# A change to a kernel

A Trainium2 kernel in raw Bass. Each change is traced through the code before it is run; then its result is given, and at the end why.

## The inputs

From the reference program:

~~~python
kernel_name = 'mk_xattn_ffn_d1_seqx_r4_57e658'
~~~

The reference program's inputs, by name, type and shape:

~~~text
x: float32 [4, 512, 256]
ctx_1024: float32 [4, 1601, 256]
L0_xattn_Wq: float32 [256, 256]
L0_xattn_bq: float32 [256]
L0_xattn_Wk: float32 [256, 256]
L0_xattn_bk: float32 [256]
L0_xattn_Wv: float32 [256, 256]
L0_xattn_bv: float32 [256]
L0_xattn_Wo: float32 [256, 256]
L0_xattn_bo: float32 [256]
L0_ffn_gate_w: float32 [8, 256]
L0_ffn_w_up: float32 [8, 768, 256]
L0_ffn_w_down: float32 [8, 256, 384]
L0_ffn_sg_gate: float32 [384, 256]
L0_ffn_sg_up: float32 [384, 256]
L0_ffn_sg_down: float32 [256, 384]
~~~

## The kernel

This version passes the check below. Parts that the changes do not touch are left out, as marked.

~~~python
from contextlib import ExitStack
import concourse.bass as bass
from concourse import mybir
P = 128
F32 = mybir.dt.float32
F32R = mybir.dt.float32r
BF16 = mybir.dt.bfloat16
I32 = mybir.dt.int32
ALU = mybir.AluOpType
ACT = mybir.ActivationFunctionType
AX = mybir.AxisListType
NUM_HEADS = 16
# ... lines 13 to 15 left out
DMA = 16
def build(nc, x, ctxT, wqT, bq, wkT, bk, wvT, bv, woT, bo, gwT, wupT, wdnT, sgT, suT, sdT, out):
    B, S, D = x.shape
    H = NUM_HEADS
    DK = D // H
    HG = P // 32
    NG = H // HG
    HH = P // DK
    C = D // P
    QT = S // P
    N = B * S
    T = N // P
    E = gwT.shape[1]
    HALF = sgT.shape[1]
# ... lines 30 to 34 left out
    NJ = TOP_K * T
    NCOL = 2
    NX = 4
    WHO = 2 * TOP_K
    SUM_OF = [t % 2 for t in range(NT)]
    SUMS = [[SUM_OF[:t].count(i) for t in range(NT + 1)] for i in range(2)]
    SCALE = float(DK) ** -0.5
# ... lines 42 to 47 stand in the diff
            return ctx.enter_context(nc.sbuf_tensor(name, shape, dt))
        def sem(name):
            return ctx.enter_context(nc.semaphore(name))
        xn_d = nc.dram_tensor("normed_rows", (N + P, D + WHO), F32, kind="Internal").ap()
        acc = [nc.dram_tensor(f"sum_rows{i}", (N + P, D), F32, kind="Internal").ap() for i in range(2)]
        A = ctx.enter_context(nc.psum_tensor("set_a", [P, 4, 512], F32))
        Bk = ctx.enter_context(nc.psum_tensor("set_b", [P, 4, 512], F32))
        pv_bank = Bk[:, 3, :]
        xs_all = sb("x_res", [P, T, D])
        with nc.sbuf_tensor("w_down", [P, M, E * D], F32) as wdn:
            pass
        wdn_lo = sb("w_down_lo", [P, M, E * D], F32R)
        wsg = sb("w_sg", [P, C, HALF])
        wsu = sb("w_su", [P, C, HALF])
        wsd = sb("w_sd", [P, M, D])
# ... lines 63 to 75 left out
        mean = sb("mean", [P, T])
        rstd = sb("rstd", [P, T])
# ... lines 78 to 114 left out
        qstack = part(2 * HH * S // 2).bitcast(BF16).rearrange("p (a h n) -> p a h n", a=2, h=HH)
        kstack = part(2 * HH * S // 2).bitcast(BF16).rearrange("p (a h n) -> p a h n", a=2, h=HH)
        val = part(2 * S).rearrange("p (a n) -> p a n", a=2)
        rem = part(2 * S).rearrange("p (a n) -> p a n", a=2)
        parts = part(2 * 3 * S // 2).bitcast(BF16).rearrange("p (a i n) -> p a i n", a=2, i=3)
# ... lines 120 to 122 left out
        mrows = part(S // 2).bitcast(BF16)
        vaug = part(QT * H * 32).rearrange("p (k h w) -> p k h w", k=QT, h=H)
# ... lines 125 to 133 left out
        bo_bc = part(D)
# ... lines 135 to 137 left out
        zeros = part(D + WHO)
        xs = [attn, attnT.rearrange("p c (k d) -> p (c k) d", d=D)]
# ... lines 140 to 180 left out
        ld_k, ld_q, ld_ctx, ld_v, ld_o, ld_cv, ld_moe, ld_up = (sem(n) for n in
            ("ld_k", "ld_q", "ld_ctx", "ld_v", "ld_o", "ld_cv", "ld_moe", "ld_up"))
        consts, pads, fills, pad_rows = sem("consts"), sem("pads"), sem("fills"), sem("pad_rows")
        xn_stored, acc_zeroed = sem("xn_stored"), sem("acc_zeroed")
        st_done, ln_step, std_ready, xs_ready = sem("st_done"), sem("ln_step"), sem("std_ready"), sem("xs_ready")
        mean_done = sem("mean_done")
        val_ready, part1_ready, rem_ready, part2_ready, parts_ready = (sem(n) for n in
            ("val_ready", "part1_ready", "rem_ready", "part2_ready", "parts_ready"))
        rows_in = [sem(f"rows_in{g}") for g in range(NG)]
        mpart_step, mparts_ready, max_in = (sem(n) for n in
            ("mpart_step", "mparts_ready", "max_in"))
        bo_added = sem("bo_added")
        pv_full, pv_free = sem("pv_full"), sem("pv_free")
        a_full, a_free, b_full, b_free = sem("a_full"), sem("a_free"), sem("b_full"), sem("b_free")
# ... lines 195 to 212 left out
        def heads_in_pair(k):
            return max(2, min(HG, 1024 // ((k + 1) * P)) & ~1)
        def heads_in_bank(k):
            return 1 if k < 2 else min(HG, 512 // (S - k * P))
        R_JOBS = [(k, h, heads_in_pair(k)) for k in range(QT - 1, -1, -1) for h in range(0, HG, heads_in_pair(k))]
        A_GRP = len(R_JOBS)
        A_PRO = 3 + 2 * A_GRP
        A_PER = NG * A_GRP + 2 + 2 + 1 + 1
        A_ALL = A_PRO + B * A_PER - 2 * A_GRP - 3
        S_JOBS = [(k, h, heads_in_bank(k)) for k in range(QT) for h in range(0, HG, heads_in_bank(k))]
        S_N = len(S_JOBS)
        B_SLOT = S_N + 1
        SLOT = [("R", 0), ("PV", 0), ("R", 1), ("PV", 1), ("R", 2),
                ("S", 0), ("R", 3), ("S", 1), ("R", 4), ("S", 2), ("S", 3), ("R", 5), ("S", 4), ("S", 5),
                ("S", 6), ("S", 7), ("PV", 2), ("PV", 3), ("S", 8), ("MAX", 0), ("S", 9), ("S", 10)]
        LOGITS_IN = [A[:, 0, :], A[:, 1, :], pv_bank, A[:, 0, :]]
        assert A_ALL % 2 == 0
        MAX_AT = 9
        assert [n for kind, n in SLOT if kind == "R"] == list(range(A_GRP))
# ... lines 232 to 238 stand in the diff
        B_LAST = B_ATT + B * B_PER - B_SLOT - 1 - NA
        B_LN2 = [B_LAST, B_LAST + C, B_LAST + 2 * C + NA, B_LAST + 3 * C + NA]
        assert B == 4
        assert A_PER % 2 == 0 and B_PER % 3 == 0 and B_SLOT % 3 == 0
        def bank(par):
            return Bk[:, (par - B) % 3, :]
# ... lines 245 to 251 left out
        def down_piece(w, i):
            return w[:, i // 2, i % 2 * E * D // 2:(i % 2 + 1) * E * D // 2]
        block = ctx.enter_context(nc.Block())
        @block.sync
        def _(sp):
            x_t = x.rearrange("b (k p) d -> b p k d", p=P)
            def load_x(b):
                sp.dma_start(xs_all[:, b * QT:(b + 1) * QT, :], x_t[b]).then_inc(ld_x[b], DMA)
            def load_ctx(b, done):
                sp.dma_start(cT[:, :, b * S:(b + 1) * S],
                             ctxT[b].rearrange("(c p) n -> p c n", p=P)[:, :, 0:S]).then_inc(done, DMA)
            load_x(0)
            sp.dma_start(wk, wkT.rearrange("(c p) n -> p c n", p=P)).then_inc(ld_k, DMA)
            load_ctx(0, ld_k)
# ... lines 266 to 297 stand in the diff
                n_b = B_ATT + b * B_PER
                if not final:
                    sp.wait_ge(a_full, A_PRO + b * A_PER - 1)
                    sp.dma_start(cV, ctxT[bass.ds(b + 1, 1)].rearrange("o (c p) n -> p (o c) n", p=P)[:, :, 0:S]
# ... lines 302 to 313 stand in the diff
                        sp.dma_start(rows[0:N].rearrange("(t p) d -> p t d", p=P),
                                     zeros[:, 0:D].rearrange("p (o d) -> p o d", o=1).to_broadcast([P, T, D])
# ... lines 316 to 330 stand in the diff
            def rows_of(dram, b):
                return dram[b * S:(b + 1) * S, 0:D].rearrange("(k p) d -> p k d", p=P)
            for b in range(B - 1):
                sp.wait_ge(xs_ready, B + b + 1)
                sp.dma_start(rows_of(xn_d, b), xn2[:, b * QT:(b + 1) * QT, :]).then_inc(xn_stored, DMA)
            sp.wait_ge(a_free, A_ALL)
            sp.wait_ge(pad_rows, DMA)
            sp.wait_ge(acc_zeroed, 2 * DMA)
            for c in range(C):
                sp.dma_start(wup[:, c, :], wupT[c * P:(c + 1) * P]).then_inc(ld_up, DMA)
            sp.wait_ge(who_ready, TOP_K)
            sp.dma_start(xn_d[0:N, D:D + WHO].rearrange("(t p) i -> p t i", p=P), who).then_inc(who_stored, DMA)
            sp.wait_ge(e_up, NT)
            for i in (1, 0):
                sp.wait_ge(added[i], DMA * SUMS[i][NT])
                for b in range(B):
                    sp.dma_start(y_sum[i][:, b * QT:(b + 1) * QT, :], rows_of(acc[i], b)).then_inc(y_in[i][b], DMA)
            sp.wait_ge(stored, DMA * 2 * B)
        @block.gpsimd
        def _(pool):
# ... lines 351 to 359 left out
            pool.wait_ge(pads, 5)
            g.affine_select(out=identb[:], in_=identb[:], compare_op=ALU.not_equal, fill=1.0, base=0,
                            pattern=[[-1, P]], channel_multiplier=1).then_inc(consts, 1)
            g.affine_select(out=maskb[:], in_=maskb[:], compare_op=ALU.is_ge, fill=MASKED, base=0,
                            pattern=[[-1, P]], channel_multiplier=1).then_inc(consts, 1)
# ... lines 365 to 381 stand in the diff
            def remainders(u):
                for a in range(2):
                    pool_turn(part1_ready, 2 * u + a + 1)
                    g.tensor_tensor(rem[:, a, :], val[:, a, :], parts[:, a, 0, :], ALU.subtract).then_inc(rem_ready, 1)
            def part3(u):
                for a in range(2):
                    pool_turn(part2_ready, 2 * u + a + 1)
                    g.tensor_tensor(parts[:, a, 2, :], rem[:, a, :], parts[:, a, 1, :],
                                    ALU.subtract).then_inc(parts_ready, 1)
            def mask_group(n, last=False, split=None):
                if split is not None:
                    remainders(split)
                for k in range(QT):
                    if k == 2 and split is not None:
                        part3(split)
                    jobs = sum(job[0] <= k for job in S_JOBS)
                    pool_turn(b_free, n + jobs + (1 if jobs > MAX_AT and not last else 0))
# ... lines 399 to 410 stand in the diff
            g.iota(io8, [[0, T], [1, E]], base=E, channel_multiplier=0,
                   allow_small_or_imprecise_dtypes=True).then_inc(rconsts, 1)
            g.iota(k128, [[0, E], [P, T]], base=0, channel_multiplier=0,
                   allow_small_or_imprecise_dtypes=True).then_inc(rconsts, 1)
            g.iota(tio, [[1, NT], [0, E]], base=0, channel_multiplier=0,
# ... lines 416 to 420 left out
            def count(dst, pattern, base, per_partition):
                g.iota(dst, pattern, base=base, channel_multiplier=per_partition,
                       allow_small_or_imprecise_dtypes=True).then_inc(rconsts, 1)
            count(io_slot, [[1, P]], 0, 0)
            count(io_tile, [[1, NT]], 0, 0)
            count(row_of, [[0, TOP_K], [P, T]], -N, 0)
            count(io_p, [[0, 1]], 0, 1)
            count(io_np, [[0, 1]], N, 1)
# ... lines 429 to 433 left out
            def rows_in_tile(t):
                g.indirect_dma_start(e_x[:, t % NX, :], None, xn_d,
                                     bass.IndirectOffsetOnAxis(token_of[:, t:t + 1], 0)).then_inc(e_in[t % NX], DMA)
            def add_rows(t):
# ... lines 438 to 441 left out
                g.indirect_dma_start(acc[i], bass.IndirectOffsetOnAxis(token_of[:, t:t + 1], 0),
                                     e_y[:, t % 2, :], None, compute_op=ALU.add).then_inc(added[i], DMA)
# ... lines 444 to 454 left out
        def _(pe):
            mm, tr = nc.tensor.matmul, nc.tensor.transpose
            def ln_transposes(b):
                pe.wait_ge(xs_ready, b + 1)
                for c in range(C):
                    for j in range(QT):
                        last = tr(Bk[:, 2 * LN_PAIR[b] + c, j * P:(j + 1) * P],
                                  xs[b % 2][:, j, c * P:(c + 1) * P], ident[:])
                last.then_inc(b_full, 1)
            def rowmax_scores(g, j, n, par):
                pe.wait_ge(a_free, n - 1)
                k, h0, heads = R_JOBS[j]
                w = (k + 1) * P
                in_bank = heads // 2 if k else HG
                for i in range(heads):
                    h = g % 2 * HG + h0 + i
                    dst = pair(A, par)[:, i // in_bank, i % in_bank * w:(i % in_bank + 1) * w]
# ... lines 472 to 474 left out
                last.then_inc(a_full, 1)
            def maxima(n, par, g_count, first=False):
                pe.wait_ge(mparts_ready, g_count)
                if not first:
                    pe.wait_ge(b_free, n - 2)
                for k in range(QT):
                    last = mm(bank(par)[0:3 * HG, k * P:(k + 1) * P],
                              mparts[:, k].rearrange("p i h -> p (i h)"), identb[:], start=True, stop=True)
                last.then_inc(b_full, 1)
            def scoresT(g, j, n, par):
                pe.wait_ge(b_free, n - 2)
                k, h0, heads = S_JOBS[j]
# ... lines 487 to 491 left out
                last.then_inc(b_full, 1)
            def probs_v(g, count, k):
                if k == 0:
                    pe.wait_ge(pv_free, count)
                pe.wait_ge(p_masked, count * QT + k + 1)
                for h in range(HG):
                    last = mm(pv_bank[32 * h:32 * h + 32, k * P:S], vaug[:, k, HG * g + h, :],
# ... lines 499 to 501 left out
            def project_v(n, par, b, src=cV, tiles=range(QT)):
                if tiles[0] == 0:
                    pe.wait_ge(a_free, n - 1)
                    if src is cV:
                        pe.wait_ge(ld_cv, DMA * b)
                for k in tiles:
                    for c in range(C):
                        last = mm(pair(A, par)[:, k // 2, (k % 2) * D:(k % 2 + 1) * D],
                                  src[:, c, k * P:(k + 1) * P], wv[:, c, :], start=c == 0, stop=c == C - 1)
                if tiles[-1] == QT - 1:
                    last.then_inc(a_full, 1)
            def project(par, a, half, b):
                w, src = ((wq, xnT), (wk, cT))[a]
                for c in range(C):
# ... lines 516 to 543 stand in the diff
                     pv=True):
                at = 0
                if projection:
                    projection(*rows)
                    at = 1
                if wait_rows:
                    pe.wait_ge(*wait_rows)
                for kind, j in SLOT:
                    if kind == "R" and rows:
                        rowmax_scores((g + 1) % NG, j, rows[0] + at + j, rows[1] + at + j)
                    elif kind == "PV" and pv:
                        probs_v((g - 1) % NG, count - 1, j)
                    elif kind == "S":
                        if j == 0:
                            pe.wait_ge(max_in, DMA * (count + 1))
                        skip = 1 if rows and j >= MAX_AT else 0
                        scoresT(g, j, n_b + j + skip, par_b + j + skip)
                    elif kind == "MAX" and rows:
                        maxima(n_b + MAX_AT, par_b + MAX_AT, count + 2)
            pe.wait_ge(b_free, B_GRP0)
            slot(0, 0, B_GRP0, B_GRP0, (3 + A_GRP, 3 + A_GRP), wait_rows=(rows_in[1], DMA * 12), pv=False)
            pe.wait_ge(a_free, A_PRO)
            def ln2_transposes(b):
                pe.wait_ge(xs_ready, B + b + 1)
                for c in range(C):
                    n = B_LN2[b] + c
                    pe.wait_ge(b_free, n - 2)
                    for j in range(QT):
                        last = tr(bank(n)[:, j * P:(j + 1) * P], xn2[:, b * QT + j, c * P:(c + 1) * P], ident[:])
                    last.then_inc(b_full, 1)
            def logits(b):
# ... lines 575 to 578 left out
                pe.wait_ge(b_free, B_LN2[b] + C)
# ... lines 580 to 589 left out
            def batch(b, final):
                n_a, par_a = A_PRO + b * A_PER, A_PRO
                n_b, par_b = B_ATT + b * B_PER, B_ATT
                count = b * NG
                def next_half(half):
                    def projection(n, par):
                        pe.wait_ge(a_free, n - 1)
                        project(par, 0, half, b + 1)
                        project(par, 1, half, b + 1).then_inc(a_full, 1)
                    return None if final else projection
                for g in range(1, NG):
                    wait_rows = ((rows_in[g + 1], DMA * 12 * (b + 1)) if g + 1 < NG else
                                 (rows_in[0], DMA * 12 * (b + 2)) if not final else None)
                    projection = next_half(g // 2) if g != 2 else None
                    rows = None if final and g == 3 else (n_a, par_a)
                    slot(g, count + g, n_b, par_b, rows, projection, wait_rows)
                    if rows is not None:
                        jobs = A_GRP + (projection is not None)
                        n_a, par_a = n_a + jobs, par_a + jobs
                        n_b, par_b = n_b + 1, par_b + 1
                    n_b, par_b = n_b + S_N, par_b + S_N
                if final:
# ... lines 612 to 614 left out
                    n_b, par_b = n_b + C, par_b + C
                else:
                    slot(0, count + NG, n_b, par_b, (n_a, par_a), wait_rows=(rows_in[1], DMA * 12 * (b + 2)))
                    n_a, par_a = n_a + A_GRP, par_a + A_GRP
                    n_b, par_b = n_b + B_SLOT, par_b + B_SLOT
                pe.wait_ge(pv_free, count + NG)
                for i in range(2):
# ... lines 622 to 626 left out
                    last.then_inc(a_full, 1)
# ... lines 628 to 630 left out
                else:
                    ln2_transposes(1)
                    n_b, par_b = n_b + C, par_b + C
                pe.wait_ge(a_free, n_a)
                for tiles in A_TILES:
                    pe.wait_ge(b_free, n_b - 2)
# ... lines 637 to 639 left out
                    last.then_inc(b_full, 1)
                    n_b, par_b = n_b + 1, par_b + 1
# ... lines 642 to 647 left out
                pe.wait_ge(b_free, n_b)
# ... lines 649 to 652 left out
                last.then_inc(a_full, 1)
# ... lines 654 to 717 left out
            def up(t, a, e):
                pe.wait_ge(e_xTr, t + 1)
                for i in range(2):
                    for c in range(C):
                        cols = bass.ds(e * (2 * HALF) + i * HALF, HALF)
                        dst = A[:, 2 * a + i, 0:HALF]
# ... lines 724 to 734 left out
            def down(t, a, e):
# ... lines 736 to 738 left out
                dst = Bk[:, 2, 0:D]
# ... lines 740 to 750 left out
            first = [expert(t) for t in range(3)]
# ... lines 752 to 786 left out
        def _(act):
            copy = lambda o, i: nc.scalar.activation(o, i, ACT.Copy)
# ... lines 789 to 792 left out
            def part1(u, n, moved=None):
                if moved is not None:
                    groups, count = moved
                    for g in groups:
                        act.wait_ge(rows_in[g], DMA * 12 * count)
                for a in range(2):
                    act.wait_ge(*((val_ready, u + 1), (a_free, n + 1))[a])
                    copy(parts[:, a, 0, :], val[:, a, :]).then_inc(part1_ready, 1)
            def part2(u):
                for a in range(2):
                    act.wait_ge(rem_ready, 2 * u + a + 1)
                    copy(parts[:, a, 1, :], rem[:, a, :]).then_inc(part2_ready, 1)
# ... lines 805 to 829 stand in the diff
                                         ACT.Exp).then_inc(b_free, 1)
                    n, par = n + 1, par + 1
                    if split is not None and (k, h + heads) == (1, HG):
                        part2(split)
                    if j in down:
                        down_hi(down[j])
                return n, par
            def ln2_copies(b):
                for c in range(C):
                    n = B_LN2[b] + c
                    act.wait_ge(b_full, n + 1)
                    copy(xn2T[:, c, b * S:(b + 1) * S], bank(n)).then_inc(b_free, 1)
            def p_v(g, count):
                act.wait_ge(pv_full, count + 1)
                copy(oT[:, g, :], pv_bank).then_inc(pv_free, 1)
            def batch(b, final):
                n, par = B_ATT + b * B_PER, B_ATT
                n_a = A_PRO + b * A_PER
                count = b * NG
                for g in range(1, NG):
                    u = None
# ... lines 851 to 857 stand in the diff
                    p_v(NG - 1, count + NG - 1)
                    ln2_copies(0)
# ... lines 860 to 876 stand in the diff
            def logits_copy(b):
                act.wait_ge(lt_full, b + 1)
                copy(lgT[b], LOGITS_IN[b][0:E, :]).then_inc(lt_read, 1)
            ln2_copies(2)
            logits_copy(0)
            logits_copy(1)
            deviations(3, T - QT, T)
            logits_copy(2)
            act.wait_ge(xs_ready, 2 * B)
            nc.scalar.dma_start(xn_d[(B - 1) * S:N, 0:D].rearrange("(k p) d -> p k d", p=P),
                                xn2[:, (B - 1) * QT:T, :]).then_inc(xn_stored, DMA)
# ... lines 888 to 895 left out
            def hi_parts(pieces):
                for i in pieces:
                    copy(piece(wup_hi, i), piece(wup, i)).then_inc(up_hi, 1)
# ... lines 899 to 920 left out
            def hidden_t(t, a):
                act.wait_ge(e_ht, t + 1)
                copy(e_hT_hi[:, a], Bk[:, 1, 0:M * P].rearrange("p (c n) -> p c n", c=M)).then_inc(e_hThi, 1)
# ... lines 924 to 947 left out
            for c in range(2 * B):
# ... lines 949 to 953 left out
                nc.scalar.dma_start(o_t[:, two, :], xs_all[:, two, :]).then_inc(stored, DMA)
        @block.vector
        def _(dve):
            v = nc.vector
            def moments(i, lo, hi, seen):
                me, mo, qe, qo = (stats[:, lo:hi, k] for k in (1, 4, 2, 5))
                mean_, a, c = mean[:, lo:hi], st_a[:, lo:hi], st_c[:, lo:hi]
                dve.wait_ge(st_done, seen)
                v.tensor_tensor(mean_, me, mo, ALU.add).then_inc(ln_step, 1)
                v.tensor_tensor(c, qe, qo, ALU.add).then_inc(ln_step, 1)
                v.tensor_tensor(a, me, mo, ALU.subtract).then_inc(ln_step, 1)
                dve.wait_ge(ln_step, 5 * i + 3)
                v.scalar_tensor_tensor(out=a, in0=a, scalar=0.25, in1=a, op0=ALU.mult,
                                       op1=ALU.mult).then_inc(ln_step, 1)
                v.tensor_scalar(mean_, mean_, 0.5, None, ALU.mult).then_inc(mean_done, 1)
                v.tensor_scalar(c, c, 1.0 / D, EPS, ALU.mult, ALU.add).then_inc(mean_done, 1)
                dve.wait_ge(ln_step, 5 * i + 4)
                dve.wait_ge(mean_done, 3 * i + 2)
                v.tensor_tensor(a, a, c, ALU.add).then_inc(ln_step, 1)
                dve.wait_ge(std_ready, i + 1)
                v.reciprocal(rstd[:, lo:hi], std[:, lo:hi]).then_inc(mean_done, 1)
                dve.wait_ge(mean_done, 3 * i + 3)
            def normalised(b, dst):
                for j in range(QT):
                    t = b * QT + j
                    last = v.tensor_scalar(dst(j), xs_all[:, bass.ds(t, 1), :], mean[:, bass.ds(t, 1)],
                                           rstd[:, bass.ds(t, 1)], ALU.subtract, ALU.mult)
                return last
            def statistics(b):
                dve.wait_ge(ld_x[b], DMA)
                for j in range(QT):
                    v.bn_stats(stats[:, b * QT + j, :], xs_all[:, b * QT + j, :]).then_inc(st_done, 1)
            def values(n, half, par):
                dve.wait_ge(a_full, n + 1)
                for a, (bias, scale) in enumerate(((bqc, SCALE), (bkc, 1.0))):
                    last = v.tensor_scalar(val[:, a, :], pair(A, par)[:, a, :], bias[:, half:half + 1], scale,
                                           ALU.add, ALU.mult)
                    last.then_inc(a_free if a else val_ready, 1)
            def remainders(u):
                for a in range(2):
                    dve.wait_ge(part1_ready, 2 * u + a + 1)
                    v.tensor_tensor(rem[:, a, :], val[:, a, :], parts[:, a, 0, :], ALU.subtract).then_inc(rem_ready, 1)
            def part3(u):
                for a in range(2):
                    dve.wait_ge(part2_ready, 2 * u + a + 1)
                    last = v.tensor_tensor(parts[:, a, 2, :], rem[:, a, :], parts[:, a, 1, :], ALU.subtract)
                    last.then_inc(parts_ready, 1)
            statistics(0)
# ... lines 1002 to 1011 stand in the diff
                bb = bv_bc.rearrange("p (o h i) -> p o h i", o=1, h=H).to_broadcast([P, QT, H, DK])
                v.tensor_tensor(vaug[:, :, :, 0:DK], vv, bb, ALU.add).then_inc(a_free, 1)
# ... lines 1014 to 1023 stand in the diff
                if k:
                    src = pair(A, par)[:, :, 0:heads // 2 * (k + 1) * P].rearrange("p a (h n) -> p a h n",
                                                                                 h=heads // 2)
                    dst = mneg[:, k, h:h + heads].rearrange("p (a h) -> p a h", a=2)
                else:
                    src = pair(A, par)[:, 0, :].rearrange("p (h n) -> p h n", h=HG)
                    dst = mneg[:, k, :]
                v.tensor_reduce(dst, src, AX.X, ALU.max, negate=True).then_inc(a_free, 1)
            def max_parts(n, g_count):
# ... lines 1033 to 1036 left out
                v.tensor_tensor(mrem, mneg, mparts[:, :, 0, :], ALU.subtract).then_inc(mpart_step, 1)
                dve.wait_ge(mpart_step, s0 + 2)
                v.tensor_copy(mparts[:, :, 1, :], mrem).then_inc(mpart_step, 1)
                dve.wait_ge(mpart_step, s0 + 3)
                v.tensor_tensor(mparts[:, :, 2, :], mrem, mparts[:, :, 1, :], ALU.subtract).then_inc(mparts_ready, 1)
            for g in range(2):
# ... lines 1043 to 1057 stand in the diff
                                ALU.subtract).then_inc(dn_lo, 1)
            def batch(b, final):
                n, par = A_PRO + b * A_PER, A_PRO
                for g in range(1, NG + 1):
                    splits = g in (1, 3) and not final
                    if final and g >= NG - 1:
# ... lines 1064 to 1070 left out
                    max_parts(n, b * NG + g + 2)
                if final:
                    for i in range(2 * M):
                        down_lo(i)
                    moments(2, 0, T - QT, 2 * T - QT)
                    normalised(0, ln2_row(0)).then_inc(xs_ready, 1)
                    normalised(1, ln2_row(1)).then_inc(xs_ready, 1)
                for i in range(2):
                    dve.wait_ge(a_full, n + 1)
                    o = pair(A, par).rearrange("p k (h w) -> p k h w", w=32)
                    rci = rc[:, 2 * i:2 * i + 2, :]
                    v.reciprocal(rci, o[:, :, :, DK]).then_inc(rc_ready, 1)
                    dve.wait_ge(rc_ready, 2 * b + i + 1)
                    v.tensor_tensor(attn[:, 2 * i:2 * i + 2, :].rearrange("p k (h i) -> p k h i", h=H),
                                    o[:, :, :, 0:DK],
                                    rci.rearrange("p k (h o) -> p k h o", o=1).to_broadcast([P, 2, H, DK]),
                                    ALU.mult).then_inc(a_free, 1)
                    n, par = n + 1, par + 1
                if not final:
                    add_v(n, par)
                    n, par = n + 1, par + 1
# ... lines 1092 to 1097 stand in the diff
                dve.wait_ge(a_free, n + 1)
                for j in range(QT):
                    v.bn_stats(stats[:, bass.ds(b * QT + j, 1), :],
# ... lines 1101 to 1107 stand in the diff
            moments(3, T - QT, T, 2 * T)
            normalised(3, ln2_row(3)).then_inc(xs_ready, 1)
            steps = [0]
            def link(ins):
                steps[0] += 1
                ins.then_inc(route, 1)
                dve.wait_ge(route, steps[0])
            def over_e(col):
                return col.rearrange("p (t o) -> p t o", o=1).to_broadcast([P, T, E])
# ... lines 1117 to 1120 left out
            def shared_h(b, m):
                dve.wait_ge(s_sg, b * M + m + 1)
                up_ = (A[:, 1, :], A[:, 3, :])[(b * M + m) % 2]
                v.tensor_tensor(sg[:, m, :], up_, sg[:, m, :], ALU.mult).then_inc(s_h, 1)
            def shared_y(b):
                dve.wait_ge(s_y, b + 1)
                rows = xs_all[:, bass.ds(b * QT, QT), :]
                v.tensor_tensor(rows, Bk[:, 2:4, :].rearrange("p a (k d) -> p (a k) d", k=2), rows,
                                ALU.add).then_inc(s_yfree, 1)
# ... lines 1130 to 1140 left out
            v.tensor_tensor(dl, m2, m1, ALU.subtract).then_inc(d_ready, 1)
            v.tensor_tensor(selb, oh1, oh2, ALU.add).then_inc(sel_ready, 1)
# ... lines 1143 to 1148 left out
            v.tensor_tensor(who[:, :, 1:2], ex.rearrange("p (t o) -> p t o", o=1), who[:, :, 0:1],
                            ALU.mult).then_inc(who_ready, 1)
# ... lines 1151 to 1192 left out
            def lo_part(i):
                dve.wait_ge(up_hi, i + 1)
                v.tensor_tensor(piece(wup_lo, i), piece(wup, i), piece(wup_hi, i), ALU.subtract).then_inc(up_lo, 1)
# ... lines 1196 to 1199 left out
            hot_slots(range(T + T // 2, NJ)).then_inc(hot_built, 1)
# ... lines 1201 to 1206 left out
            v.tensor_reduce(tok, lists, AX.X, ALU.add).then_inc(hot_read, 1)
            dve.wait_ge(hot_read, 1)
            v.tensor_scalar(token_of[:], tok, io_np, None, ALU.add).then_inc(lists_ready, 1)
# ... lines 1210 to 1215 left out
            def rows_lo(t, a):
                dve.wait_ge(e_xhi, t + 1)
                v.tensor_tensor(e_xT_lo[:, a], Bk[:, 0, 0:C * P].rearrange("p (c n) -> p c n", c=C),
                                e_xT_hi[:, a], ALU.subtract).then_inc(e_xTr, 1)
            def weights(t, x, first=False):
# ... lines 1221 to 1223 left out
                v.scalar_tensor_tensor(out=both, in0=e_x[:, x, D + TOP_K:D + WHO], scalar=expert_f[:, bass.ds(t, 1)],
                                       in1=e_x[:, x, D:D + TOP_K], op0=ALU.is_equal, op1=ALU.mult).then_inc(e_w2, 1)
                dve.wait_ge(e_w2, t + 1)
                v.tensor_reduce(weight_of[:, bass.ds(t, 1)], both, AX.X, ALU.add).then_inc(e_wr, 1)
            def hidden(t, a):
                dve.wait_ge(e_sgr, t + 1)
                v.tensor_tensor(e_h[:, a, :], A[:, 2 * a + 1, 0:HALF], e_sg[:, a, :], ALU.mult).then_inc(e_hr, 1)
            def hidden_lo(t, a):
                dve.wait_ge(e_hThi, t + 1)
                v.tensor_tensor(e_hT_lo[:, a], Bk[:, 1, 0:M * P].rearrange("p (c n) -> p c n", c=M),
                                e_hT_hi[:, a], ALU.subtract).then_inc(e_hTr, 1)
            def result(t, a, free=None):
# ... lines 1236 to 1238 left out
                v.tensor_scalar(e_y[:, a, :], Bk[:, 2, 0:D], weight_of[:, bass.ds(t, 1)], None,
                                ALU.mult).then_inc(e_yr, 1)
# ... lines 1241 to 1282 left out
            def add_sum(i, at, ready):
                dve.wait_ge(*ready)
                v.tensor_tensor(xs_all[:, at, :], xs_all[:, at, :], y_sum[i][:, at, :], ALU.add).then_inc(y_added, 1)
# ... lines 1286 to 1293 left out
            for i in range(2):
                dve.wait_ge(y_added, B + 2 * (B - 1) + i + 1)
                rows = xs_all[:, (B - 1) * QT + 2 * i:(B - 1) * QT + 2 * i + 2, :]
                v.tensor_tensor(rows, Bk[:, 2 + i, :].rearrange("p (k d) -> p k d", k=2), rows,
                                ALU.add).then_inc(s_yfree, 1)
# ... lines 1299 to 1329 left out
~~~

## The check

Each version is built for the chip and then run in the instruction-level simulator with its race detector on. The run must end, and the outputs must be finite and agree with the reference within bounds. A version can fail by a data race, a semaphore race, a deadlock, NaN or inf, wrong values, a read of memory that it has not written, or a refusal by the build. The simulator fills memory that was never written with NaN and refuses most reads of bytes that still belong to an earlier tile.

## Change 1, to the kernel above

~~~diff
--- before.py
+++ after.py
@@ -42,6 +42,7 @@
     Q_PART = (0, 0, 1, 1, 0, 2)
     K_PART = (0, 1, 0, 1, 2, 0)
     ROWS = DK * len(Q_PART)
+    PAIR_OF_ONES = 1.0 + 0x3F80 * 2.0 ** -23
     assert S == 512 and D == 256 and H == 2 * HH and ROWS == 96
     with ExitStack() as ctx:
         def sb(name, shape, dt=F32):
@@ -232,7 +233,7 @@
         assert [n for kind, n in SLOT if kind == "S"] == list(range(S_N))
         A_TILES = [range(i, min(i + 3, C * QT)) for i in range(0, C * QT, 3)]
         NA = len(A_TILES)
-        LN_JOB, LN_PAIR, MAX_0 = (0, 2, 3, 4), (0, 0, 1, 0), 1
+        LN_JOB, LN_PAIR, MAX_0 = (0, 1, 2, 3), (0, 0, 1, 0), 4
         B_GRP0 = B + 1
         B_ATT = B_GRP0 + B_SLOT
         B_PER = NG * B_SLOT + NA
@@ -266,32 +267,33 @@
             sp.dma_start(wq, wqT.rearrange("(c p) n -> p c n", p=P)).then_inc(ld_q, DMA)
             sp.dma_start(bqc, bq).then_inc(ld_q, DMA)
             sp.dma_start(bkc, bk).then_inc(ld_q, DMA)
-            load_x(1)
+            for b in range(1, B):
+                load_x(b)
             sp.dma_start(wv, wvT.rearrange("(c p) n -> p c n", p=P)).then_inc(ld_v, DMA)
             sp.dma_start(bv_bc, bv.partition_broadcast(P)).then_inc(ld_v, DMA)
-            for b in range(2, B):
-                load_x(b)
             for b in range(1, B):
                 load_ctx(b, ld_ctx)
             sp.dma_start(wo, woT.rearrange("(c p) n -> p c n", p=P)).then_inc(ld_o, DMA)
             sp.dma_start(bo_bc, bo.partition_broadcast(P)).then_inc(ld_o, DMA)
-            def stack(g, u):
+            def stack_part(g, u, a, part):
                 half, mine = g // 2, slice(g % 2 * 64, g % 2 * 64 + 64)
                 heads = slice(g % 2 * HG, g % 2 * HG + HG)
-                for part, made in enumerate((part1_ready, part2_ready, parts_ready)):
-                    for a, (dst, order) in enumerate(((qstack, Q_PART), (kstack, K_PART))):
-                        sp.wait_ge(made, 2 * u + a + 1)
-                        for j, part_of in enumerate(order):
-                            if part_of == part:
-                                sp.dma_start(dst[DK * j:DK * (j + 1), half, heads, :],
-                                             parts[mine, a, part, :]).then_inc(rows_in[g], DMA)
-            def max_rows(g, n):
-                sp.wait_ge(b_free, n + 1)
-                h = g % 2 * HG
-                sp.dma_start(qstack[ROWS:ROWS + 3, g // 2, h:h + HG, :], mrows[0:3 * HG, :]).then_inc(max_in, DMA)
-            stack(0, 0)
-            stack(1, 0)
-            max_rows(0, MAX_0)
+                dst, order = ((qstack, Q_PART), (kstack, K_PART))[a]
+                sp.wait_ge((part1_ready, part2_ready, parts_ready)[part], 2 * u + a + 1)
+                for j, part_of in enumerate(order):
+                    if part_of == part:
+                        sp.dma_start(dst[DK * j:DK * (j + 1), half, heads, :],
+                                     parts[mine, a, part, :]).then_inc(rows_in[g], DMA)
+            def stack(g, u):
+                for part in range(3):
+                    for a in range(2):
+                        stack_part(g, u, a, part)
+            stack_part(0, 0, 0, 0)
+            stack_part(0, 0, 1, 0)
+            for part in (1, 2):
+                stack_part(0, 0, 0, part)
+            for part in range(3):
+                stack_part(1, 0, 0, part)
             stack(2, 1)
             stack(3, 1)
             def batch(b, final):
@@ -302,12 +304,11 @@
                                  ).then_inc(ld_cv, DMA)
                 if not final:
                     stack(0, 2 * b + 2)
-                max_rows(2, n_b + MAX_AT)
                 if not final:
                     sp.wait_ge(b_full, n_b + B_SLOT)
                     stack(1, 2 * b + 2)
-                max_rows(3, n_b + B_SLOT + MAX_AT)
                 if final:
+                    sp.wait_ge(max_in, DMA * NG * B)
                     for w, w_dram in ((wsg, sgT), (wsu, suT), (wsd, sdT), (gw, gwT)):
                         sp.dma_start(w[:], w_dram.rearrange("(c p) n -> p c n", p=P)).then_inc(ld_moe, DMA)
                     for rows in acc:
@@ -316,15 +317,12 @@
                                      ).then_inc(acc_zeroed, DMA)
                 else:
                     stack(2, 2 * b + 3)
-                    max_rows(0, n_b + 2 * B_SLOT + MAX_AT)
                     sp.wait_ge(b_full, n_b + 3 * B_SLOT)
                     stack(3, 2 * b + 3)
-                    max_rows(1, n_b + 3 * B_SLOT + MAX_AT)
                     sp.dma_start(wdn[:, bass.ds(b, 1), :], wdnT[bass.ds(b * P, P)].rearrange("p (o n) -> p o n", o=1)
                                  ).then_inc(ld_dn, DMA)
             sp.wait_ge(fills, 3)
             sp.dma_start(xn_d[N:N + P, :], zeros).then_inc(pad_rows, DMA)
-            max_rows(1, B_GRP0 + MAX_AT)
             with sp.Fori(0, B - 1) as b:
                 batch(b, False)
             batch(B - 1, True)
@@ -365,17 +363,27 @@
             g.affine_select(out=beforeb[:], in_=beforeb[:], compare_op=ALU.is_ge, fill=1.0, base=0,
                             pattern=[[-1, P]], channel_multiplier=1).then_inc(consts, 1)
             pool.wait_ge(consts, 4)
-            g.memset(kstack[ROWS:P], 1.0).then_inc(fills, 1)
-            pool.wait_ge(fills, 1)
+            pool.wait_ge(xs_ready, 1)
+            g.memset(vaug, 1.0).then_inc(fills, 1)
             g.memset(zeros, 0.0).then_inc(fills, 1)
-            g.memset(vaug, 1.0).then_inc(fills, 1)
+            pool.wait_ge(fills, 2)
+            g.memset(kstack[ROWS:P].rearrange("p a h n -> p (a h n)").bitcast(F32), PAIR_OF_ONES).then_inc(fills, 1)
+            pool.wait_ge(fills, 3)
             g.memset(credit[:, 0:1], 0.0).then_inc(s_yfree, 1)
             g.memset(credit[:, 1:2], 0.0).then_inc(e_yr, 1)
-            pool.wait_ge(ld_o, DMA * 2)
-            pool.wait_ge(xs_ready, B)
-            g.tensor_tensor(xs_all[:], xs_all[:],
-                            bo_bc.rearrange("p (o d) -> p o d", o=1).to_broadcast([P, T, D]),
-                            ALU.add).then_inc(bo_added, 1)
+            pool.wait_ge(mean_done, 6)
+            for b in range(1, B):
+                if b > 1:
+                    pool.wait_ge(b_full, LN_JOB[b - 2] + 1)
+                for j in range(QT):
+                    t = b * QT + j
+                    last = g.tensor_scalar(xs[b % 2][:, j:j + 1, :], xs_all[:, t:t + 1, :], mean[:, t:t + 1],
+                                           rstd[:, t:t + 1], ALU.subtract, ALU.mult)
+                last.then_inc(xs_ready, 1)
+            def add_bo(b):
+                rows = xs_all[:, bass.ds(b * QT, QT), :]
+                g.tensor_tensor(rows, rows, bo_bc.rearrange("p (o d) -> p o d", o=1).to_broadcast([P, QT, D]),
+                                ALU.add).then_inc(bo_added, 1)
             def pool_turn(signal, count):
                 pool.wait_ge(signal, count)
                 pool.sem_inc(pool_turns)
@@ -399,12 +407,20 @@
                     diag = pT[k][:, :, 0:P]
                     g.affine_select(out=diag, in_=diag, compare_op=ALU.is_ge, fill=0.0, base=0,
                                     pattern=[[0, HG], [1, P]], channel_multiplier=-1).then_inc(p_masked, 1)
+            remainders(1)
+            part3(1)
             mask_group(B_GRP0)
+            pool.wait_ge(ld_o, DMA * 2)
+            pool.wait_ge(xs_ready, B)
             with pool.Fori(0, B - 1) as b:
                 for s in range(NG):
                     mask_group(B_ATT + b * B_PER + s * B_SLOT, split={0: 2 * b + 2, 2: 2 * b + 3}.get(s))
+                    if s == 1:
+                        add_bo(b)
             for s in range(NG - 1):
                 mask_group(B_ATT + (B - 1) * B_PER + s * B_SLOT, last=s == NG - 2)
+                if s == 1:
+                    add_bo(B - 1)
             pool.wait_ge(a_free, A_ALL)
             g.iota(io, [[0, T], [1, E]], base=0, channel_multiplier=0,
                    allow_small_or_imprecise_dtypes=True).then_inc(rconsts, 1)
@@ -516,28 +532,30 @@
                     last = mm(pair(A, par)[:, a, :], w[:, c, half * P:(half + 1) * P],
                               src[:, c, bass.ds(b * S, S)], start=c == 0, stop=c == C - 1)
                 return last
-            pe.wait_ge(ld_k, 2 * DMA)
-            for half in range(2):
-                project(half, 1, half, 0)
             pe.wait_ge(consts, 1)
             ln_transposes(0)
+            pe.wait_ge(ld_k, 2 * DMA)
+            project(0, 1, 0, 0)
             pe.wait_ge(b_free, 1)
             pe.wait_ge(ld_q, 3 * DMA)
-            for half in range(2):
-                project(half, 0, half, 0).then_inc(a_full, 1)
+            project(0, 0, 0, 0).then_inc(a_full, 1)
+            project(1, 1, 1, 0)
+            project(1, 0, 1, 0).then_inc(a_full, 1)
             pe.wait_ge(ld_v, DMA * 2)
             project_v(2, 2, 0, cT)
             pe.wait_ge(consts, 4)
-            pe.wait_ge(fills, 3)
             pe.wait_ge(rows_in[0], DMA * 12)
             for j in range(A_GRP):
                 rowmax_scores(0, j, 3 + j, 3 + j)
-            maxima(MAX_0, B + 2, 1, first=True)
-            ln_transposes(1)
-            pe.wait_ge(b_free, MAX_0 + 1)
-            ln_transposes(2)
+                if j == 1:
+                    ln_transposes(1)
+                if j == 3:
+                    ln_transposes(2)
             pe.wait_ge(b_free, LN_JOB[1] + 1)
             ln_transposes(3)
+            pe.wait_ge(b_free, LN_JOB[2] + 1)
+            maxima(MAX_0, B + 2, 1, first=True)
+            pe.wait_ge(fills, 3)
             pe.wait_ge(ld_ctx, DMA * (B - 1))
             pe.wait_ge(ld_o, DMA * 2)
             def slot(g, count, n_b, par_b, rows=None, projection=None, wait_rows=None,
@@ -805,25 +823,43 @@
             def ln_copy(b):
                 act.wait_ge(b_full, LN_JOB[b] + 1)
                 copy(xnT[:, :, b * S:(b + 1) * S], pair(Bk, LN_PAIR[b])).then_inc(b_free, 1)
+            def stack_keys(g, kinds):
+                mine, heads = slice(g * 64, g * 64 + 64), slice(g * HG, g * HG + HG)
+                for part in kinds:
+                    act.wait_ge((part1_ready, part2_ready, parts_ready)[part], 2)
+                    for j, part_of in enumerate(K_PART):
+                        if part_of == part:
+                            nc.scalar.dma_start(kstack[DK * j:DK * (j + 1), 0, heads, :],
+                                                parts[mine, 1, part, :]).then_inc(rows_in[g], DMA)
+            def max_rows(n, par, g):
+                act.wait_ge(b_full, n + 1)
+                copy(mrows[0:3 * HG, :], bank(par)[0:3 * HG, :]).then_inc(b_free, 1)
+                act.wait_ge(b_free, n + 1)
+                h = g % 2 * HG
+                nc.scalar.dma_start(qstack[ROWS:ROWS + 3, g // 2, h:h + HG, :], mrows[0:3 * HG, :]
+                                    ).then_inc(max_in, DMA)
             ln_copy(0)
             part1(0, 0)
             part2(0)
+            stack_keys(0, (1, 2))
             deviations(1, QT, T)
+            stack_keys(1, (0, 1, 2))
+            ln_copy(1)
             part1(1, 1, ((0, 1), 1))
+            ln_copy(2)
             part2(1)
-            def max_rows(n, par):
-                act.wait_ge(b_full, n + 1)
-                copy(mrows[0:3 * HG, :], bank(par)[0:3 * HG, :]).then_inc(b_free, 1)
+            ln_copy(3)
+            max_rows(MAX_0, B + 2, 0)
             def down_hi(i):
                 if i == 0:
                     act.wait_ge(ld_dn, DMA * M)
                 copy(down_piece(wdn_hi, i), down_piece(wdn, i)).then_inc(dn_hi, 1)
-            def exps(n, par, pv=None, rows=True, split=None, down={}):
+            def exps(n, par, pv=None, rows=None, split=None, down={}):
                 for j, (k, h, heads) in enumerate(S_JOBS):
                     if pv and j == MAX_AT:
                         p_v(*pv)
-                    if rows and j == MAX_AT:
-                        max_rows(n, par)
+                    if rows is not None and j == MAX_AT:
+                        max_rows(n, par, rows)
                         n, par = n + 1, par + 1
                     act.wait_ge(b_full, n + 1)
                     nc.scalar.activation(pT[k][:, h:h + heads, :], bank(par)[:, 0:heads * (S - k * P)],
@@ -851,7 +887,8 @@
                     if g != 2 and not final:
                         u, job = (2 * b + 2, n_a) if g == 1 else (2 * b + 3, n_a + 2 * A_GRP + 1)
                         part1(u, job, ((2, 3), b + 1) if g == 1 else ((0, 1), b + 2))
-                    n, par = exps(n, par, (g - 1, count + g - 1), not (final and g == NG - 1), u,
+                    n, par = exps(n, par, (g - 1, count + g - 1),
+                                  None if final and g == NG - 1 else (g + 1) % NG, u,
                                   {3: 2 * g - 2, 7: 2 * g - 1} if final else {})
                 if final:
                     deviations(2, 0, T - QT)
@@ -860,17 +897,14 @@
                     ln2_copies(1)
                     n, par = n + 2 * C, par + 2 * C
                 else:
-                    n, par = exps(n, par, (NG - 1, count + NG - 1))
+                    n, par = exps(n, par, (NG - 1, count + NG - 1), 1)
                 for tiles in A_TILES:
                     act.wait_ge(b_full, n + 1)
                     w = len(tiles) * P
                     copy(attnT.rearrange("p c n -> p (c n)")[:, tiles[0] * P:tiles[0] * P + w],
                          bank(par)[:, 0:w]).then_inc(b_free, 1)
                     n, par = n + 1, par + 1
-            max_rows(MAX_0, B + 2)
-            for b in range(1, B):
-                ln_copy(b)
-            exps(B_GRP0, B_GRP0)
+            exps(B_GRP0, B_GRP0, None, 1)
             with act.Fori(0, B - 1) as b:
                 batch(b, False)
             batch(B - 1, True)
@@ -1002,10 +1036,13 @@
             moments(0, 0, QT, QT)
             normalised(0, lambda j: xs[0][:, j:j + 1, :]).then_inc(xs_ready, 1)
             statistics(1)
+            statistics(2)
             values(0, 0, 0)
             remainders(0)
             part3(0)
             values(1, 1, 1)
+            statistics(3)
+            moments(1, QT, T, T)
             def add_v(n, par):
                 dve.wait_ge(a_full, n + 1)
                 vv = pair(A, par).rearrange("p a (k h i) -> p (a k) h i", k=2, h=H)
@@ -1014,10 +1051,6 @@
             dve.wait_ge(fills, 3)
             dve.wait_ge(ld_v, DMA * 2)
             add_v(2, 2)
-            for b in range(2, B):
-                statistics(b)
-            moments(1, QT, T, T)
-            normalised(1, lambda j: xs[1][:, j:j + 1, :]).then_inc(xs_ready, 1)
             def rowmax(j, n, par):
                 k, h, heads = R_JOBS[j]
                 dve.wait_ge(a_full, n + 1)
@@ -1043,15 +1076,7 @@
                 for j in range(A_GRP):
                     n = 3 + g * A_GRP + j
                     rowmax(j, n, n)
-                    if g == 0 and j == 1:
-                        remainders(1)
-                    if g == 0 and j == 3:
-                        part3(1)
                 max_parts(3 + (g + 1) * A_GRP, g + 1)
-                if g == 0:
-                    for b in range(2, B):
-                        dve.wait_ge(b_full, LN_JOB[b - 2] + 1)
-                        normalised(b, lambda j: xs[b % 2][:, j:j + 1, :]).then_inc(xs_ready, 1)
             def down_lo(i):
                 dve.wait_ge(dn_hi, i + 1)
                 v.tensor_tensor(down_piece(wdn_lo, i), down_piece(wdn, i), down_piece(wdn_hi, i),
@@ -1092,6 +1117,7 @@
                 if final:
                     normalised(2, ln2_row(2)).then_inc(xs_ready, 1)
                 dve.wait_ge(a_full, n + 1)
+                dve.wait_ge(bo_added, b + 1)
                 rows = xs_all[:, bass.ds(b * QT, QT), :]
                 v.tensor_tensor(rows, pair(A, par).rearrange("p a (k d) -> p (a k) d", k=2), rows,
                                 ALU.add).then_inc(a_free, 1)
@@ -1101,7 +1127,6 @@
                                xs_all[:, bass.ds(b * QT + j, 1), :]).then_inc(st_done, 1)
             def ln2_row(b):
                 return lambda j: xn2[:, b * QT + j:b * QT + j + 1, 0:D]
-            dve.wait_ge(bo_added, 1)
             with dve.Fori(0, B - 1) as b:
                 batch(b, False)
             batch(B - 1, True)
~~~

### Trace

1. The hunks, in order.
- `PAIR_OF_ONES` is new.
- `LN_JOB` becomes (0,1,2,3) and `MAX_0` becomes 4, renumbering the prologue's `b_full`/`b_free` jobs.
- SP: `load_x` moves earlier; `stack` splits into `stack_part`; SP's `max_rows` goes; `rows_in[0]` and `rows_in[1]` are shared with ACT.
- SP `batch`: the `max_rows` calls go; the final batch waits on `max_in`.
- Pool: fills reordered, `kstack` fill as F32; normalisation of batches 1 to 3 into `xs`; `add_bo`.
- Pool: `remainders(1)`, `part3(1)` in the prologue; `add_bo(b)` at `s == 1`.
- PE prologue reordered; `fills` wait moved later.
- ACT: `stack_keys`, `max_rows` with its own DMA, `exps(rows=g)`.
- DVE: statistics and `moments(1)` earlier; unit 1 split work and normalisation removed; `bo_added` wait per batch.

2. Constants. HG = 4, NG = 4, DK = 16, QT = 4, T = 16, HH = 8. `R_JOBS` has 2+2+1+1 = 6 jobs, so A_GRP = 6, matching ("R", 5). `S_JOBS` has 4+4+2+1 = 11, B_SLOT = 12, B_GRP0 = 5. `PAIR_OF_ONES` has bits 0x3F803F80, two bf16 ones. The mantissa 0x3F80 is exact in fp32. The operand is SBUF from partition 96, legal for Pool.

3. `rows_in` counts in the prologue. Q_PART has three part 0, two part 1, one part 2; K_PART the same.
- `rows_in[0]`: SP q part 0 (3), k part 0 (3), q parts 1 and 2 (3); ACT `stack_keys(0, (1, 2))` (3). Total 12.
- `rows_in[1]`: SP q (6), ACT `stack_keys(1, (0, 1, 2))` (6). Total 12.
Waits are at the full `DMA * 12`, and destination rows are disjoint. `stack_keys` waits for value 2 = `2*0 + 1 + 1`, the right count for keys of unit 0. `part1(1, 1, ((0, 1), 1))` waits for both totals before it overwrites `parts`.

4. B jobs. PE increments `b_full` in the order ln0, ln1, ln2, ln3, maxima: 1 to 5. ACT increments `b_free` in the same order, and `ln_copy(b)` waits for `b + 1`. Banks: ln1 writes banks 0,1 after `pe.wait_ge(b_free, 1)`. ln2 writes banks 2,3, fresh. ln3 writes 0,1 after `b_free >= 2`, the copy of ln1. `maxima` uses `bank(6)` = bank 2 after `b_free >= 3`, the copy of ln2. `pe.wait_ge(b_free, B_GRP0)` closes the prologue at 5.

5. Does the prologue deadlock? DVE `moments(1)` waits for `std_ready >= 2` from ACT `deviations(1, QT, T)`, which follows `stack_keys(0, (1, 2))`, needing only `part3(0)`, earlier on DVE. The wait inside `deviations` is left out. DVE then waits for `fills >= 3`; Pool's fills need only `consts` and `xs_ready >= 1`. `add_v(2, 2)` brings `a_free` to 3. PE rowmax job j waits for `a_free >= 2 + j`. `ln_transposes(1)` after j = 1 needs `xs_ready >= 2`, from Pool after `mean_done >= 6`. Pool b = 2 waits `b_full >= 1`, b = 3 waits `b_full >= 2`; both come before ln2 on PE. Pool `remainders(1)` needs ACT `part1(1)`, which follows `ln_copy(1)`. `part2(1)` follows `ln_copy(2)`, needing `xs_ready >= 3`, made before `remainders(1)`. No cycle appears.

6. Reuse of `xs`. Pool writes `xs[0]` for b = 2 after ln0's transposes (`b_full >= 1`), and `xs[1]` for b = 3 after ln1's (`b_full >= 2`). `mean` and `rstd` columns 4 to 15 are covered by `mean_done >= 6`, the reciprocal of `moments(1)`. `xs_ready` 1 comes from DVE and Pool waits for it before incrementing, so values 2 to 4 are ordered.

7. Unit 1 on Pool: are `rem` and `val` safe? Pool writes `rem[a]` after `part1_ready >= 3 + a`. ACT issued that after waiting for `rows_in[0]` full, which includes part 2 DMAs for q and k, so DVE `part3(0)` had read `rem`. The old `values(1, 1, 1)` position relative to `part3(0)` is unchanged. The `pool_turn` counter is incremented four more times, eight with waits counted once each being wrong: `remainders` 2 plus `part3` 2 gives four. Any consumer of `pool_turns` is in lines left out; no printed wait names it.

8. ACT's `max_rows`. The copy increments `b_free`, then `act.wait_ge(b_free, n + 1)` precedes the DMA. Group arguments: prologue 0; `exps(B_GRP0, ...)` 1; slots g = 1, 2, 3 give 2, 3, 0; the last gives 1. This matches the removed SP calls. `rows is not None` keeps group 0. Is `mrows` overwritten while the previous DMA reads it? The next copy waits for `b_full` of a `maxima` that follows `pe.wait_ge(max_in, DMA * (count + 1))` at ("S", 0) in that slot, which counts the previous DMA. The same chain keeps one DMA in flight on `max_in`. The `qstack` rows written were last read four slots earlier, before that `maxima`.

9. Waits lost with SP's `max_rows`, which waited on `b_free >= n + 1`.
- `stack(0, 2b+2)` still follows the `a_full` wait; the removed `max_rows(1)` before the loop is dominated by `a_full >= A_PRO + b*A_PER - 1` only partly. `part1_ready` for unit 2b+2 comes from ACT after the `exps` of group 0 and needs `values`, after `a_full` of the projection in slot 1, which PE issues after slot 0's scores. Group 0 rows are free.
- `stack(1, ...)` waits `b_full >= n_b + B_SLOT`, the end of slot 1.
- `stack(2, 2b+3)` waits for unit 2b+3, whose projection opens slot 3, after slot 2's scores. `stack(3, ...)` keeps its `b_full` wait.
- Final batch: total `max_in` DMAs are 2 + 3×4 + 2 = 16 = NG×B. The last follows the copy that the old wait awaited, so the new wait is stronger and can be met.
- The `wdn` load lost its wait on `b_free >= n_b + 3*B_SLOT + MAX_AT + 1`. `wdn` is released at once, so its bytes alias `wdn_lo`, allocated next with the same shape. It now follows `b_full >= n_b + 3*B_SLOT` and unit 2b+3's parts.

10. The moved `pe.wait_ge(fills, 3)`. `rowmax_scores` now runs before it; its operand rows are left out. From j = 1 on, `a_free >= 3` comes from `add_v`, after DVE's `fills >= 3`. Job j = 0 waits only `a_free >= 2`. It is exposed only if it reads `kstack[ROWS:P]`; the `qstack` rows above ROWS are unwritten at that time in both versions, since `maxima` follows, which points to rows 0 to 95. `zeros` and `vaug` readers wait for 3, and the increments are ordered by `pool.wait_ge(fills, 2)`.

11. PE projections. Each group opens with `start=c == 0` in its own bank; `a_full` 1 follows K and Q of half 0, and 2 follows half 1. `xnT` is read after `b_free >= 1`.

12. `add_bo(b)` updates `xs_all` rows after `xs_ready >= B`, Pool's own last normalisation, and after `ld_o`. The Trainium skill, page "GPSIMD Engine Reference", warns that consecutive Pool instructions need a wait; this one supplies it. DVE's statistics finished before `mean_done >= 6`. DVE's add waits `bo_added >= b + 1`. In the final batch DVE's `moments(2)` and `normalised` touch rows 0 to 11 only, while `add_bo(3)` touches 12 to 15.

13. No printed line yields a certain fault. Open points are the `wdn` aliasing, `pool_turns` and rowmax job 0, the last two resting on omitted lines. The riskiest new access is ACT's DMA from `mrows`, closed by `act.wait_ge(b_free, n + 1)` and the PE wait on `max_in`. The forecast is a pass, with a data race as the likeliest alternative.

Verdict before the run: it passes the check (chance of passing: 62 in 100).

### Result

The version passed the check. It also gave the right result on a Trainium2 chip.

## Why change 1 passed

A near version failed with a data race:

~~~text
RaceCondition: Serialization hazard (Pool instruction with Q7 core 6 writing SBUF partitions 96-111 then Pool instruction with Q7 core 0 writing SBUF partitions 96-111): the earlier instruction is Pool instruction #16 and engine Pool is only synchronized with Pool instructions through #14 when the current instruction issues; two Q7 cores both reading, or both writing, the same 16 SBUF partitions at the same time can corrupt data and hang the Pool engine (seen on trn2 hardware). Make the Pool engine wait for the earlier instruction's completion before it issues the current one.
Earlier instruction:
[cut]
~~~

From that version to this one:

~~~diff
--- before.py
+++ after.py
@@ -43,4 +43,5 @@
     K_PART = (0, 1, 0, 1, 2, 0)
     ROWS = DK * len(Q_PART)
+    PAIR_OF_ONES = 1.0 + 0x3F80 * 2.0 ** -23
     assert S == 512 and D == 256 and H == 2 * HH and ROWS == 96
     with ExitStack() as ctx:
@@ -366,5 +367,7 @@
             g.memset(vaug, 1.0).then_inc(fills, 1)
             g.memset(zeros, 0.0).then_inc(fills, 1)
-            g.memset(kstack[ROWS:P], 1.0).then_inc(fills, 1)
+            pool.wait_ge(fills, 2)
+            g.memset(kstack[ROWS:P].rearrange("p a h n -> p (a h n)").bitcast(F32), PAIR_OF_ONES).then_inc(fills, 1)
+            pool.wait_ge(fills, 3)
             g.memset(credit[:, 0:1], 0.0).then_inc(s_yfree, 1)
             g.memset(credit[:, 1:2], 0.0).then_inc(e_yr, 1)
~~~

The change moves `g.memset(kstack[ROWS:P]...)` behind the `vaug` and `zeros` memsets on Pool. `kstack[ROWS:P]` starts at partition 96.

The near version had no wait between them. Its message names Q7 core 6, then core 0, both writing partitions 96-111, with Pool synchronized only through #14 while the earlier instruction is #16. The pair is likely the `zeros` memset and the `kstack` memset.

The rule comes from the message: two Q7 cores must not both read, or both write, the same 16 partitions at once. On trn2 this has been seen to corrupt data and hang the engine, as the message says; the near version was not run on a chip.

`pool.wait_ge(fills, 2)` closes this, since both earlier memsets must complete first. `pool.wait_ge(fills, 3)` likely does the same before the `credit` memsets; dropping it alone was not run. In the original kernel `pool.wait_ge(consts, 4)` before the `kstack` fill and `pool.wait_ge(fills, 1)` after it gave this protection.

The Trainium skill, page "GPSIMD Engine Reference", and the message agree that consecutive Pool instructions are no barrier.

The trace in hindsight. The forecast was right, but the trace missed the hazard that the near version hit. Step 2 called the partition-96 operand legal, and step 10 read `pool.wait_ge(fills, 2)` only as ordering increments; neither saw that it separates two Q7 cores. Step 13 ranked the `mrows` DMA riskiest.

Steps 3 to 9 carried the verdict; the totals 12, 12 and 16 recount correctly.

Step 8 is false in "four slots earlier": rows written in slot s were last read by the scores of slot s − 3, three slots earlier. Step 12 overstates the skill page: the page asks for a wait only where a Pool instruction reads partitions that a different core wrote in the preceding one, not between all consecutive Pool instructions.

Steps 5, 7 and 10 rested on left-out lines. The `wdn` aliasing, `pool_turns` and rowmax job 0 raised no fault in the check, and the chip result was right.

To carry over. When Pool instructions are reordered, check each one whose operand starts above partition 0, such as `kstack[ROWS:P]`, against its Pool neighbours on the same partitions. Where different Q7 cores would both read, or both write, the same 16 partitions, a wait on the earlier instruction's completion or an explicit drain must separate them.
